# A change to a kernel

A Trainium2 kernel in Tile. Each change is traced through the code before it is run; then its result is given, and at the end why.

## The inputs

The reference program's inputs, by name, type and shape:

~~~text
x: float32 [1, 4096, 512]
ctx_1024: float32 [1, 3202, 512]
itok_BxS2_4_31999: int32 [1, 3202]
ctxb_2048x64: float32 [1, 3202, 64]
L0_xattn_A: float32 [64, 64]
L0_xattn_Bmat: float32 [512, 64]
L0_xattn_Cmat: float32 [64, 512]
L0_xattn_W_in: float32 [512, 512]
L0_xattn_b_in: float32 [512]
L0_xattn_W_qkv: float32 [1536, 512]
L0_xattn_b_qkv: float32 [1536]
L0_xattn_W_o: float32 [512, 512]
L0_xattn_b_o: float32 [512]
L0_xattn_W_prog: float32 [512, 64]
L0_xattn_b_prog: float32 [512]
L0_xattn_g1: float32 [512]
L0_xattn_beta1: float32 [512]
L0_xattn_g2: float32 [512]
L0_xattn_beta2: float32 [512]
~~~

## The kernel

This version passes the check below.

~~~python
from contextlib import ExitStack
import concourse.bass as bass
import concourse.tile as tile
from concourse import mybir
from concourse.masks import make_identity
from concourse._compat import with_exitstack
F32 = mybir.dt.float32
BF16 = mybir.dt.bfloat16
I32 = mybir.dt.int32
AF = mybir.ActivationFunctionType
ALU = mybir.AluOpType
AX = mybir.AxisListType
PSUM = bass.MemoryType.PSUM
DRAM = bass.MemoryType.DRAM
T, S2, H, NH, HD, NS = 4096, 3202, 512, 8, 64, 64
P = 128
NC = H // P
NCH = 26
CK = 124
NDC = NCH // 2
GC = 4
QB = 512
NQB = T // QB
NT = QB // P
QU = QB // 2
LAG = 2
EPS = 1e-5
L = 16
WARM = 8
NCK = T // L // 2
TOL = 2.0**-21
def keys(c):
    return CK if c < GC else CK - 1
def key0(c):
    return c * (CK - 1) + min(c, GC)
@with_exitstack
def xattn_ssm_kernel(
    ctx: ExitStack,
    tc: tile.TileContext,
    x: bass.AP,
    ctx_in: bass.AP,
    ctxb: bass.AP,
    at: bass.AP,
    bmat: bass.AP,
    cmat: bass.AP,
    w_in: bass.AP,
    b_in: bass.AP,
    wqkv_t: bass.AP,
    b_qkv: bass.AP,
    wo_t: bass.AP,
    b_o: bass.AP,
    wprog_t: bass.AP,
    b_prog: bass.AP,
    g1: bass.AP,
    beta1: bass.AP,
    g2: bass.AP,
    beta2: bass.AP,
    out: bass.AP,
):
    nc = tc.nc
    dram = ctx.enter_context(tc.tile_pool(name="dram", bufs=1, space=DRAM))
    x1d = dram.tile([T, H], F32, name="x1d")
    kd = dram.tile([NC, NDC, P, 2 * CK], F32, name="kd")
    vd = dram.tile([NC, NDC, CK, 2, P], F32, name="vd")
    const = ctx.enter_context(tc.tile_pool(name="const", bufs=1))
    u = const.tile([P, L, NCK], F32, name="u")
    ident = const.tile([P, P], F32, name="ident")
    make_identity(nc, ident)
    ones = const.tile([P, HD], F32, name="ones")
    nc.vector.memset(ones, 1.0)
    neg_half = const.tile([P, 1], F32, name="neg_half")
    nc.gpsimd.memset(neg_half, -0.5)
    sel = const.tile([4, 4, P], F32, name="sel")
    nc.vector.tensor_copy(sel, ident[:4, :4].unsqueeze(2).to_broadcast([4, 4, P]))
    g1s = const.tile([P, NC], F32, name="g1s")
    be1s = const.tile([P, NC], F32, name="be1s")
    g2s = const.tile([P, NC], F32, name="g2s")
    be2s = const.tile([P, NC], F32, name="be2s")
    bqkv = const.tile([P, 3 * NC], F32, name="bqkv")
    for t, src in ((g1s, g1), (be1s, beta1), (g2s, g2), (be2s, beta2), (bqkv, b_qkv)):
        nc.sync.dma_start(t, src)
    wc = const.tile([P, NC, NS], F32, name="wc")
    bu = const.tile([P, 1], F32, name="bu")
    rowb = const.tile([P, H], F32, name="rowb")
    modb = const.tile([P, H], F32, name="modb")
    a_t = const.tile([P, P], F32, name="a_t")
    nc.vector.memset(a_t, 0.0)
    actx = ctx.enter_context(ExitStack())
    kv = actx.enter_context(tc.tile_pool(name="kv", bufs=1))
    wq = kv.tile([P, NC, H], F32, name="wq")
    wo = kv.tile([P, NC, H], F32, name="wo")
    ln = actx.enter_context(tc.tile_pool(name="ln", bufs=2))
    def normalize(xt, n, name):
        st = ln.tile([P, nc.vector.BN_STATS_DIM], F32, tag="st", name=f"st_{name}")
        nc.vector.bn_stats(st[:n], xt[:n])
        mv = ln.tile([P, nc.vector.BN_AGGR_DIM], F32, tag="mv", name=f"mv_{name}")
        nc.vector.bn_aggr(mv[:n], st[:n])
        ve = ln.tile([P, 1], F32, tag="ve", name=f"ve_{name}")
        nc.gpsimd.tensor_scalar(ve[:n], mv[:n, 1:2], EPS, None, ALU.add)
        rstd = ln.tile([P, 1], F32, tag="rstd", name=f"rstd_{name}")
        nc.gpsimd.tensor_tensor(rstd[:n], ve[:n], neg_half[:n], ALU.pow)
        nmr = ln.tile([P, 1], F32, tag="nmr", name=f"nmr_{name}")
        nc.gpsimd.tensor_scalar(
            nmr[:n], mv[:n, 0:1], rstd[:n], -1.0, ALU.mult, ALU.mult
        )
        xh = ln.tile([P, H], F32, tag="xh", name=f"xh_{name}")
        nc.scalar.activation(
            xh[:n], xt[:n], AF.Identity, bias=nmr[:n], scale=rstd[:n]
        )
        return xh
    def transposed(pool, tag, dst, xh, n, name, copy):
        tp = pool.tile([P, NC, P], F32, tag=tag, name=f"tp_{name}")
        for c in range(NC):
            nc.tensor.transpose(
                tp[:, c, :n], xh[:n, c * P : (c + 1) * P], ident[:n, :n]
            )
        copy(dst, tp[:, :, :n])
    prep = ExitStack()
    kps = prep.enter_context(tc.tile_pool(name="kps", bufs=2, space=PSUM))
    wp = prep.enter_context(tc.tile_pool(name="wkv", bufs=1))
    cin = prep.enter_context(tc.tile_pool(name="cin", bufs=3))
    ctp = prep.enter_context(tc.tile_pool(name="cT", bufs=2))
    wk = wp.tile([P, NC, H], F32, name="wk")
    wv = wp.tile([P, NC, H], F32, name="wv")
    wsrc = wqkv_t.rearrange("(c p) o -> p c o", p=P)
    nc.scalar.dma_start(wk, wsrc[:, :, H : 2 * H])
    nc.scalar.dma_start(wv, wsrc[:, :, 2 * H : 3 * H])
    nc.scalar.dma_start(wq, wsrc[:, :, 0:H])
    nc.scalar.dma_start(wo, wo_t.rearrange("(c p) o -> p c o", p=P))
    bias = const.tile([P, 3 * NC], F32, name="bias")
    for k, w in ((1, wk), (2, wv), (0, wq)):
        pb = kps.tile([P, 512], F32, tag="t", name=f"pb_{k}")
        for o in range(NC):
            for i in range(NC):
                nc.tensor.matmul(
                    pb[:, o : o + 1],
                    w[:, i, o * P : (o + 1) * P],
                    be1s[:, i : i + 1],
                    start=(i == 0),
                    stop=(i == NC - 1),
                )
        nc.vector.tensor_tensor(
            bias[:, k * NC : (k + 1) * NC],
            pb[:, :NC],
            bqkv[:, k * NC : (k + 1) * NC],
            ALU.add,
        )
        for i in range(NC):
            nc.vector.tensor_scalar(
                w[:, i, :], w[:, i, :], g1s[:, i : i + 1], None, ALU.mult
            )
    nc.vector.tensor_scalar(bias[:, :NC], bias[:, :NC], HD**-0.5, None, ALU.mult)
    for g in range(0, NCH, GC):
        chunks = range(g, min(g + GC, NCH))
        k0 = key0(g)
        n_g = sum(keys(c) for c in chunks)
        ct = ctp.tile([P, NC, GC * CK], F32, tag="ct", name=f"ct_{g}")
        for c in chunks:
            n, o = keys(c), key0(c) - k0
            xt = cin.tile([CK, H], F32, tag="cx", name=f"cx_{c}")
            nc.sync.dma_start(xt[:n], ctx_in[key0(c) : key0(c) + n, :])
            xh = normalize(xt, n, f"c{c}")
            copy = nc.vector.tensor_copy if c % 2 else nc.scalar.copy
            transposed(kps, "t", ct[:, :, o : o + n], xh, n, f"c{c}", copy)
            pv = kps.tile([P, 512], F32, tag="v", name=f"pv_{c}")
            for i in range(NC):
                nc.tensor.matmul(
                    pv[:n, :H],
                    ct[:, i, o : o + n],
                    wv[:, i, :],
                    start=(i == 0),
                    stop=(i == NC - 1),
                )
            vs = cin.tile([CK, NC, P], F32, tag="vs", name=f"vs_{c}")
            nc.scalar.copy(vs[:n], pv[:n, :H])
            nc.sync.dma_start(
                vd[:, c // 2, :n, c % 2, :].rearrange("h p d -> p h d"), vs[:n]
            )
        for hp in range(NC):
            pk = kps.tile([P, 512], F32, tag="k", name=f"pk_{g}_{hp}", bufs=3)
            for i in range(NC):
                nc.tensor.matmul(
                    pk[:, :n_g],
                    wk[:, i, hp * P : (hp + 1) * P],
                    ct[:, i, :n_g],
                    start=(i == 0),
                    stop=(i == NC - 1),
                )
            ks = cin.tile([P, GC * CK], F32, tag="ks", name=f"ks_{g}_{hp}")
            nc.scalar.activation(
                ks[:, :n_g], pk[:, :n_g], AF.Identity, bias=bias[:, NC + hp : NC + hp + 1]
            )
            for c in chunks[::2]:
                n, o = 2 * keys(c), key0(c) - k0
                nc.sync.dma_start(kd[hp, c // 2, :, :n], ks[:, o : o + n])
    prep.close()
    ps_s = actx.enter_context(tc.tile_pool(name="ps_s", bufs=2, space=PSUM))
    ps_b = actx.enter_context(tc.tile_pool(name="ps_b", bufs=1, space=PSUM))
    ps_o = actx.enter_context(tc.tile_pool(name="ps_o", bufs=1, space=PSUM))
    ps_m = actx.enter_context(tc.tile_pool(name="ps_m", bufs=2, space=PSUM))
    with tc.tile_pool(name="prep", bufs=1) as pp:
        for k in (0, NS):
            nc.scalar.dma_start(a_t[k : k + NS, k : k + NS], at)
        win = pp.tile([P, NC, H], F32, name="win")
        nc.scalar.dma_start(win, w_in.rearrange("(c p) i -> p c i", p=P))
        bm = pp.tile([P, NC, NS], F32, name="bm")
        nc.scalar.dma_start(bm, bmat.rearrange("(c p) s -> p c s", p=P))
        bi = pp.tile([P, NC], F32, name="bi")
        nc.scalar.dma_start(bi, b_in)
        pb = ps_o.tile([P, 512], F32, tag="o", name="pb")
        for c in range(NC):
            nc.tensor.matmul(
                pb[:NS, 0:1], bm[:, c, :], bi[:, c : c + 1], start=(c == 0), stop=False
            )
        for i in range(NC):
            pw = ps_m.tile([P, 512], F32, tag="m", name=f"pw_{i}")
            for c in range(NC):
                nc.tensor.matmul(
                    pw[:, :NS],
                    win[:, c, i * P : (i + 1) * P],
                    bm[:, c, :],
                    start=(c == 0),
                    stop=(c == NC - 1),
                )
            nc.vector.tensor_copy(wc[:, i, :], pw[:, :NS])
        for i in range(NC):
            nc.tensor.matmul(
                pb[:NS, 0:1], wc[:, i, :], be2s[:, i : i + 1], start=False, stop=(i == NC - 1)
            )
        for k in (0, NS):
            nc.vector.tensor_copy(bu[k : k + NS], pb[:NS, 0:1])
        for i in range(NC):
            nc.vector.tensor_scalar(
                wc[:, i, :], wc[:, i, :], g2s[:, i : i + 1], None, ALU.mult
            )
        cb = pp.tile([CK, NCH, NS], F32, name="cb")
        a = GC * CK
        nc.scalar.dma_start(
            cb[:, :GC, :], ctxb[:a, :].rearrange("(c p) d -> p c d", p=CK)
        )
        nc.scalar.dma_start(
            cb[: CK - 1, GC:, :], ctxb[a:, :].rearrange("(c p) d -> p c d", p=CK - 1)
        )
        wp_t = pp.tile([NS, H], F32, name="wp_t")
        nc.scalar.dma_start(wp_t, wprog_t)
        bp = pp.tile([1, 2, H], F32, name="bp")
        nc.scalar.dma_start(bp[:, 0, :], b_prog)
        nc.scalar.dma_start(bp[:, 1, :], b_o.rearrange("(a h) -> a h", a=1))
        pm = ps_m.tile([P, 512], F32, tag="m", name="pm")
        for c in range(NCH):
            n = keys(c)
            nc.tensor.matmul(
                pm[:NS, 0:1],
                cb[:n, c, :],
                ones[:n, 0:1],
                start=(c == 0),
                stop=(c == NCH - 1),
            )
        mean = pp.tile([NS, 1], F32, name="mean")
        nc.vector.tensor_scalar(mean, pm[:NS, 0:1], 1.0 / S2, None, ALU.mult)
        ones_row = pp.tile([1, P], F32, name="ones_row")
        nc.vector.memset(ones_row, 1.0)
        def rows(dst, k, name, terms):
            pr = ps_m.tile([P, 512], F32, tag="m", name=f"pr_{name}")
            for i, (left, right) in enumerate(terms):
                nc.tensor.matmul(
                    pr[0:1, :], left, right, start=(i == 0), stop=(i == len(terms) - 1)
                )
            row = pp.tile([1, H], F32, name=f"row_{name}")
            nc.vector.tensor_tensor(row, pr[0:1, :], bp[:, k, :], ALU.add)
            pmod = ps_m.tile([P, 512], F32, tag="m", name=f"pmod_{name}")
            nc.tensor.matmul(pmod, ones_row, row, start=True, stop=True)
            nc.vector.tensor_copy(dst, pmod)
        rows(modb, 0, "mod", [(mean, wp_t)])
        rows(
            rowb,
            1,
            "o",
            [
                (bias[:, 2 * NC + c : 2 * NC + c + 1], wo[:, c, :])
                for c in range(NC)
            ],
        )
    kp = actx.enter_context(tc.tile_pool(name="kp", bufs=NDC + 3))
    sp_ = actx.enter_context(tc.tile_pool(name="sp_", bufs=NDC + LAG + 3))
    xp = actx.enter_context(tc.tile_pool(name="xp", bufs=2))
    xnp = actx.enter_context(tc.tile_pool(name="xnp", bufs=2))
    qp = actx.enter_context(tc.tile_pool(name="qp", bufs=6))
    accp = actx.enter_context(tc.tile_pool(name="accp", bufs=2))
    op = actx.enter_context(tc.tile_pool(name="op", bufs=6))
    small = actx.enter_context(tc.tile_pool(name="small", bufs=2))
    qt, o_t = {}, {}
    def queries(Q):
        xns = []
        for half in range(2):
            xn = xnp.tile([P, NC, QU], F32, tag="xn", name=f"xn_{Q}_{half}")
            xns.append(xn)
            for t in range(NT // 2):
                r = Q * QB + half * QU + t * P
                xt = xp.tile([P, H], F32, tag="x", name=f"x_{r}", bufs=3)
                nc.sync.dma_start(xt, x[r : r + P, :])
                xh = normalize(xt, P, f"x{r}")
                yield
                transposed(
                    ps_m, "m", xn[:, :, t * P : (t + 1) * P], xh, P, f"x{r}", nc.scalar.copy
                )
                yield
        for hp in range(NC):
            pq = ps_m.tile([P, 512], F32, tag="m", name=f"pq_{Q}_{hp}")
            for half in range(2):
                for i in range(NC):
                    nc.tensor.matmul(
                        pq[:, half * QU : (half + 1) * QU],
                        wq[:, i, hp * P : (hp + 1) * P],
                        xns[half][:, i, :],
                        start=(i == 0),
                        stop=(i == NC - 1),
                    )
            t = qp.tile([P, QB], F32, tag="q", name=f"q_{Q}_{hp}")
            nc.scalar.activation(
                t, pq, AF.Identity, bias=bias[:, hp : hp + 1], scale=HD**-0.5
            )
            qt[Q, hp] = t
            yield
    def scores(w, c):
        n, q = keys(2 * c), w["q"]
        s = ps_s.tile([P, 2, 2, QU], F32, tag="s", name=f"s_{w['name']}_{c}")
        for b in range(2):
            for a in range(2):
                r = slice(a * HD, (a + 1) * HD)
                nc.tensor.matmul(
                    s[:n, a, b, :],
                    w["k"][c][r, b * n : (b + 1) * n],
                    q[r],
                    start=True,
                    stop=True,
                )
        t = sp_.tile([CK, 2, 2, QU], F32, tag="s", name=f"p_{w['name']}_{c}")
        w["s"][c] = t
        nc.scalar.copy(t[:n], s[:n])
        if c == 0:
            w["top"] = accp.tile([CK, 2, 2, QU], F32, tag="top", name=f"top_{w['name']}")
            nc.vector.tensor_copy(w["top"][:n], s[:n])
        else:
            nc.vector.tensor_tensor(w["top"][:n], s[:n], w["top"][:n], ALU.max)
    def maximum(w):
        m = small.tile([P, 2, 2], F32, tag="m", name=f"m_{w['name']}")
        for t in range(2):
            tp = ps_m.tile([P, 2, 2, CK], F32, tag="m", name=f"tt_{w['name']}_{t}")
            for a in range(2):
                for b in range(2):
                    nc.tensor.transpose(
                        tp[:, a, b, :],
                        w["top"][:, a, b, t * P : (t + 1) * P],
                        ident[:CK, :CK],
                    )
            nc.vector.tensor_reduce(
                m[:, t, :], tp.rearrange("p a b k -> p a (b k)"), AX.X, ALU.max
            )
        yield
        tm = ps_m.tile([P, 512], F32, tag="m", name=f"tm_{w['name']}")
        nc.tensor.transpose(tm[:4, :P], m.rearrange("p t a -> p (t a)"), ident)
        mt = small.tile([4, P], F32, tag="mt", name=f"mt_{w['name']}")
        nc.scalar.copy(mt, tm[:4, :P])
        mb = ps_b.tile([P, 2, QU], F32, tag="b", name=f"mb_{w['name']}")
        w["mb"] = mb
        for t in range(2):
            for a in range(2):
                nc.tensor.matmul(
                    mb[:CK, a, t * P : (t + 1) * P],
                    sel[:, 2 * t + a, :CK],
                    mt,
                    start=True,
                    stop=True,
                )
    def weights(w, c):
        n, t = keys(2 * c), w["s"][c]
        nc.vector.tensor_tensor(
            t[:n],
            t[:n],
            w["mb"][:n].unsqueeze(2).to_broadcast([n, 2, 2, QU]),
            ALU.subtract,
        )
        w["exp"] = lambda: nc.scalar.activation(t[:n], t[:n], AF.Exp)
        def sums():
            if c == 0:
                w["acc"] = accp.tile(
                    [CK, 2, 2, QU], F32, tag="acc", name=f"acc_{w['name']}"
                )
                nc.gpsimd.tensor_copy(w["acc"][:n], t[:n])
            else:
                nc.gpsimd.tensor_tensor(w["acc"][:n], w["acc"][:n], t[:n], ALU.add)
        w["sums"] = sums
    def product(w, c):
        n, t = keys(2 * c), w["s"].pop(c)
        if c == 0:
            w["po"] = ps_o.tile([P, 2, QU], F32, tag="o", name=f"po_{w['name']}")
        for b in range(2):
            for a in range(2):
                nc.tensor.matmul(
                    w["po"][a * HD : (a + 1) * HD, 0, :],
                    vts[(*w["at"][:2], c)][:n, b, a * HD : (a + 1) * HD],
                    t[:n, a, b, :],
                    start=(c == 0 and b == 0),
                    stop=(c == NDC - 1 and b == 1),
                )
    def finish(w):
        Q, hp, half = w["at"]
        if half == 0:
            o_t[Q, hp] = op.tile([P, QB], F32, tag="o", name=f"o_{Q}_{hp}")
        o = o_t[Q, hp][:, half * QU : (half + 1) * QU]
        nc.scalar.copy(o, w["po"][:, 0, :])
        yield
        yield
        pd = ps_m.tile([P, 512], F32, tag="m", name=f"pd_{w['name']}")
        for b in range(2):
            for a in range(2):
                nc.tensor.matmul(
                    pd[a * HD : (a + 1) * HD, :QU],
                    ones[:CK],
                    w["acc"][:, a, b, :],
                    start=(b == 0),
                    stop=(b == 1),
                )
        rd = op.tile([P, QU], F32, tag="rd", name=f"rd_{w['name']}", bufs=2)
        for t in range(2):
            nc.vector.reciprocal(
                rd[:, t * P : (t + 1) * P], pd[:, t * P : (t + 1) * P]
            )
            yield
        nc.gpsimd.tensor_tensor(o, o, rd, ALU.mult)
        yield
    def project(Q):
        for t in range(NT):
            r = Q * QB + t * P
            xt = xp.tile([P, H], F32, tag="x", name=f"xr_{r}", bufs=3)
            nc.sync.dma_start(xt, x[r : r + P, :])
            nc.gpsimd.tensor_tensor(xt, xt, rowb, ALU.add)
            yield
            pa = ps_m.tile([P, H], F32, tag="m", name=f"pa_{r}")
            for c in range(NC):
                nc.tensor.matmul(
                    pa,
                    o_t[Q, c][:, t * P : (t + 1) * P],
                    wo[:, c, :],
                    start=(c == 0),
                    stop=(c == NC - 1),
                )
            x1 = xp.tile([P, H], F32, tag="x1", name=f"x1_{r}")
            nc.vector.tensor_tensor(x1, pa, xt, ALU.add)
            yield
            nc.gpsimd.tensor_tensor(xt, x1, modb, ALU.add)
            nc.sync.dma_start(x1d[r : r + P, :], xt)
            xh = normalize(x1, P, f"y{r}")
            yield
            xn = xp.tile([P, NC, P], F32, tag="xn2", name=f"xn2_{r}", bufs=1)
            transposed(ps_m, "m", xn, xh, P, f"y{r}", nc.scalar.copy)
            yield
            half, c0 = divmod(r // L, NCK)
            hs = slice(half * NS, (half + 1) * NS)
            pu = ps_m.tile([P, P], F32, tag="m", name=f"pu_{r}")
            for c in range(NC):
                nc.tensor.matmul(
                    pu[hs], wc[:, c, :], xn[:, c, :], start=(c == 0), stop=(c == NC - 1)
                )
            nc.vector.tensor_scalar(
                u[hs, :, c0 : c0 + P // L].rearrange("s j c -> s c j"),
                pu[hs].rearrange("s (c j) -> s c j", j=L),
                bu[hs],
                None,
                ALU.add,
            )
            yield
    units = [(Q, hp, half) for Q in range(NQB) for hp in range(NC) for half in range(2)]
    steps = [(i, c) for i in range(len(units)) for c in range(NDC)]
    ws, first, rest = {}, [], []
    def step():
        for g in (first, rest):
            if g:
                if next(g[0], "end") == "end":
                    g.pop(0)
                return
    for _ in queries(0):
        pass
    kts, vts = {}, {}
    def load_k(i, c):
        Q, hp, half = units[i]
        if half == 0:
            t = kp.tile([P, 2 * CK], F32, tag="k", name=f"k_{Q}_{hp}_{c}")
            n = 2 * keys(2 * c)
            nc.sync.dma_start(t[:, :n], kd[hp, c, :, :n])
            kts[Q, hp, c] = t
    def load_v(i, c):
        Q, hp, half = units[i]
        if half == 0:
            t = kp.tile([CK, 2, P], F32, tag="v", name=f"v_{Q}_{hp}_{c}")
            n = keys(2 * c)
            nc.sync.dma_start(t[:n], vd[hp, c, :n])
            vts[Q, hp, c] = t
    AHEAD = 2
    for g in range(AHEAD):
        load_k(*steps[g])
    for g in range(len(steps) + NDC + LAG + 1):
        if g + AHEAD < len(steps):
            load_k(*steps[g + AHEAD])
        if g < len(steps):
            i, c = steps[g]
            Q, hp, half = units[i]
            if c == 0:
                ws[i] = dict(
                    name=f"{Q}_{hp}_{half}", at=units[i], s={}, k={},
                    q=qt[Q, hp][:, half * QU : (half + 1) * QU],
                )
                if (hp, half) == (1, 0) and Q + 1 < NQB:
                    rest.append(queries(Q + 1))
            ws[i]["k"][c] = kts[Q, hp, c]
        b = g - NDC - LAG
        if 0 <= b + AHEAD < len(steps):
            load_v(*steps[b + AHEAD])
        if 0 <= b < len(steps):
            weights(ws[steps[b][0]], steps[b][1])
        if g < len(steps):
            scores(ws[i], c)
        if 0 <= b < len(steps):
            ws[steps[b][0]]["exp"]()
            ws[steps[b][0]]["sums"]()
        if 0 <= b - 1 < len(steps):
            j, d = steps[b - 1]
            product(ws[j], d)
            if d == NDC - 1:
                first.append(finish(ws[j]))
                if units[j][1:] == (NC - 1, 1):
                    rest.insert(0, project(units[j][0]))
        for back, start in ((1, True), (2, False)):
            if 0 <= g - back < len(steps) and steps[g - back][1] == NDC - 1:
                j = steps[g - back][0]
                if start:
                    ws[j]["max"] = maximum(ws[j])
                next(ws[j]["max"], None)
        step()
    while first or rest:
        step()
    actx.close()
    sp = ctx.enter_context(tc.tile_pool(name="sp", bufs=1))
    c2 = sp.tile([P, H], F32, name="c2")
    for k in (0, NS):
        nc.sync.dma_start(c2[k : k + NS], cmat)
    a_half = sp.tile([P, P], F32, name="a_half")
    nc.vector.tensor_scalar(a_half, a_t, 0.5, None, ALU.mult)
    c_half = sp.tile([P, H], F32, name="c_half")
    nc.vector.tensor_scalar(c_half, c2, 0.5, None, ALU.mult)
    thp = ctx.enter_context(tc.tile_pool(name="thp", bufs=2))
    yp = ctx.enter_context(tc.tile_pool(name="yp", bufs=3))
    ps_z = ctx.enter_context(tc.tile_pool(name="ps_z", bufs=5, space=PSUM))
    ps_y = ctx.enter_context(tc.tile_pool(name="ps_y", bufs=3, space=PSUM))
    us = sp.tile([P, NCK], F32, name="us")
    nc.vector.memset(us[:, 0:1], 0.0)
    nc.vector.tensor_copy(us[:, 1:], u[:, L - 1, : NCK - 1])
    nc.vector.tensor_copy(us[NS:, 0:1], u[:NS, L - 1, NCK - 1 :])
    he = [sp.tile([P, NCK], F32, name=f"he{i}") for i in range(2)]
    h = sp.tile([P, L, NCK], F32, name="h")
    ok = sp.tile([P, NCK], F32, name="ok")
    def move(dst, t):
        nc.vector.tensor_copy(dst[:, 1:], t[:, : NCK - 1])
        nc.vector.tensor_copy(dst[NS:, 0:1], t[:NS, NCK - 1 :])
    def sweep(first, start, name, each=None):
        banks = {}
        for j in range(first, L):
            q = j // 4
            if q not in banks:
                z = ps_z.tile([P, 4, NCK], F32, tag="z", name=f"z_{name}_{q}")
                if q:
                    nc.tensor.matmul(
                        z, a_t, u[:, 4 * q - 1 : 4 * q + 3, :], start=True, stop=True
                    )
                else:
                    nc.tensor.matmul(z[:, 0, :], a_t, us, start=True, stop=True)
                    nc.tensor.matmul(
                        z[:, 1:, :], a_t, u[:, :3, :], start=False, stop=True,
                        skip_group_check=True,
                    )
                banks[q] = z
            zj = banks[q][:, j % 4, :]
            before = h[:, j - 1, :] if j > first else start
            if before is not None:
                nc.tensor.matmul(
                    zj, a_half, before, start=False, stop=True, skip_group_check=True
                )
            th = thp.tile([P, NCK], F32, tag="th", name=f"th_{name}_{j}")
            nc.scalar.activation(th, zj, AF.Tanh, scale=0.5)
            nc.vector.scalar_tensor_tensor(h[:, j, :], th, 1.0, zj, ALU.add, ALU.mult)
            if each is not None:
                each(j)
    x1r = x1d.rearrange("(v c j) o -> v j c o", v=2, j=L)
    outr = out.rearrange("(v c j) o -> v j c o", v=2, j=L)
    def output(j, name):
        for v in range(2):
            s = slice(v * NS, (v + 1) * NS)
            xr = yp.tile([P, H], F32, tag=f"xr{v}", name=f"xr_{name}_{j}_{v}")
            nc.sync.dma_start(xr, x1r[v, j])
            py = ps_y.tile([P, H], F32, tag="y", name=f"py_{name}_{j}_{v}")
            nc.tensor.matmul(py, h[s, j, :], c_half[s], start=True, stop=False)
            nc.tensor.matmul(py, u[s, j, :], c2[s], start=False, stop=True)
            y = yp.tile([P, H], F32, tag=f"y{v}", name=f"y_{name}_{j}_{v}")
            nc.vector.tensor_tensor(y, py, xr, ALU.add)
            nc.scalar.dma_start(outr[v, j], y)
    for t in he:
        nc.vector.memset(t[:, 0:1], 0.0)
    sweep(L - WARM, None, "a")
    move(he[0], h[:, L - 1, :])
    sweep(0, he[0], "b")
    move(he[1], h[:, L - 1, :])
    sweep(0, he[1], "c", each=lambda j: output(j, "c"))
    top = sp.tile([P, 1], F32, name="top")
    nc.vector.tensor_reduce(
        top, h[:, L - 1, :], AX.X, ALU.max, apply_absolute_value=True
    )
    nc.vector.tensor_scalar(top, top, TOL, None, ALU.mult)
    df = sp.tile([P, NCK], F32, name="df")
    move(he[0], h[:, L - 1, :])
    nc.vector.tensor_tensor(df, he[0], he[1], ALU.subtract)
    nc.vector.tensor_scalar(ok, df, top, None, ALU.is_le)
    nc.vector.tensor_scalar(df, df, -1.0, None, ALU.mult)
    nc.vector.tensor_scalar(df, df, top, None, ALU.is_le)
    nc.vector.tensor_tensor(ok, ok, df, ALU.mult)
    bad = sp.tile([P, 1], F32, name="bad")
    nc.vector.tensor_reduce(bad, ok, AX.X, ALU.add, negate=True)
    nc.vector.tensor_scalar(bad, bad, float(NCK), None, ALU.add)
    pbad = ps_y.tile([P, H], F32, tag="y", name="pbad")
    nc.tensor.matmul(pbad[0:1, 0:1], bad, ones[:, 0:1], start=True, stop=True)
    nbad = sp.tile([1, 1], I32, name="nbad")
    nc.vector.tensor_copy(nbad, pbad[0:1, 0:1])
    n = nc.values_load(nbad[0:1, 0:1], min_val=0, max_val=P * NCK)
    with tc.If(n > 0):
        with tc.For_i(0, 2 * NCK, 1):
            sweep(0, he[0], "r")
            move(he[0], h[:, L - 1, :])
        for j in range(L):
            output(j, "r")
def _columns(a):
    return a.reshape(-1, P).T
_L = "L0_xattn_"
_INS = [
    ("x", lambda a: a[0]),
    ("ctx_1024", lambda a: a[0]),
    ("ctxb_2048x64", lambda a: a[0]),
    (_L + "A", lambda a: a.T),
    (_L + "Bmat", None),
    (_L + "Cmat", None),
    (_L + "W_in", None),
    (_L + "b_in", _columns),
    (_L + "W_qkv", lambda a: a.T),
    (_L + "b_qkv", _columns),
    (_L + "W_o", lambda a: a.T),
    (_L + "b_o", None),
    (_L + "W_prog", lambda a: a.T),
    (_L + "b_prog", lambda a: a.reshape(1, -1)),
    (_L + "g1", _columns),
    (_L + "beta1", _columns),
    (_L + "g2", _columns),
    (_L + "beta2", _columns),
]
def kernel(**inputs):
    import numpy as _np
    import concourse.bacc as _bacc
    import concourse.tile as _tile
    from concourse import mybir as _mybir
    from concourse.bass_utils import run_bass_kernel_spmd as _run
    nc = _bacc.Bacc("TRN2", target_bir_lowering=False, num_devices=1)
    arrays, args = {}, []
    for name, lay in _INS:
        a = _np.asarray(inputs[name])
        a = _np.ascontiguousarray(lay(a) if lay else a)
        arrays[f"in_{name}_dram"] = a
        args.append(
            nc.dram_tensor(
                f"in_{name}_dram", a.shape, _mybir.dt.from_np(a.dtype), kind="ExternalInput"
            ).ap()
        )
    args.append(nc.dram_tensor("out_dram", (T, H), F32, kind="ExternalOutput").ap())
    with _tile.TileContext(nc) as tc:
        xattn_ssm_kernel(tc, *args)
    r = _run(nc, [arrays], core_ids=[0])
    return r.results[0]["out_dram"].reshape(1, T, H)
~~~

## The check

Each version is built for the chip and then run in the instruction-level simulator with its race detector on. The run must end, and the outputs must be finite and agree with the reference within bounds. A version can fail by a data race, a semaphore race, a deadlock, NaN or inf, wrong values, a read of memory that it has not written, or a refusal by the build. The simulator fills memory that was never written with NaN and refuses most reads of bytes that still belong to an earlier tile. Tile gives a tile its slot at its first write; tiles of one tag take their slots in the order in which the code first writes them, while other ready work may be reordered; a deadlock over slots is found when the kernel is built.

## Change 1, to the kernel above

~~~diff
--- before.py
+++ after.py
@@ -70,8 +70,6 @@
     nc.vector.memset(ones, 1.0)
     neg_half = const.tile([P, 1], F32, name="neg_half")
     nc.gpsimd.memset(neg_half, -0.5)
-    sel = const.tile([4, 4, P], F32, name="sel")
-    nc.vector.tensor_copy(sel, ident[:4, :4].unsqueeze(2).to_broadcast([4, 4, P]))
     g1s = const.tile([P, NC], F32, name="g1s")
     be1s = const.tile([P, NC], F32, name="be1s")
     g2s = const.tile([P, NC], F32, name="g2s")
@@ -90,7 +88,7 @@
     wq = kv.tile([P, NC, H], F32, name="wq")
     wo = kv.tile([P, NC, H], F32, name="wo")
     ln = actx.enter_context(tc.tile_pool(name="ln", bufs=2))
-    def normalize(xt, n, name):
+    def normalize(xt, n, name, later=False):
         st = ln.tile([P, nc.vector.BN_STATS_DIM], F32, tag="st", name=f"st_{name}")
         nc.vector.bn_stats(st[:n], xt[:n])
         mv = ln.tile([P, nc.vector.BN_AGGR_DIM], F32, tag="mv", name=f"mv_{name}")
@@ -103,11 +101,13 @@
         nc.gpsimd.tensor_scalar(
             nmr[:n], mv[:n, 0:1], rstd[:n], -1.0, ALU.mult, ALU.mult
         )
-        xh = ln.tile([P, H], F32, tag="xh", name=f"xh_{name}")
-        nc.scalar.activation(
-            xh[:n], xt[:n], AF.Identity, bias=nmr[:n], scale=rstd[:n]
-        )
-        return xh
+        def scaled():
+            xh = ln.tile([P, H], F32, tag="xh", name=f"xh_{name}")
+            nc.scalar.activation(
+                xh[:n], xt[:n], AF.Identity, bias=nmr[:n], scale=rstd[:n]
+            )
+            return xh
+        return scaled if later else scaled()
     def transposed(pool, tag, dst, xh, n, name, copy):
         tp = pool.tile([P, NC, P], F32, tag=tag, name=f"tp_{name}")
         for c in range(NC):
@@ -281,7 +281,7 @@
                 for c in range(NC)
             ],
         )
-    kp = actx.enter_context(tc.tile_pool(name="kp", bufs=NDC + 3))
+    kp = actx.enter_context(tc.tile_pool(name="kp", bufs=NDC + 4))
     sp_ = actx.enter_context(tc.tile_pool(name="sp_", bufs=NDC + LAG + 3))
     xp = actx.enter_context(tc.tile_pool(name="xp", bufs=2))
     xnp = actx.enter_context(tc.tile_pool(name="xnp", bufs=2))
@@ -299,7 +299,10 @@
                 r = Q * QB + half * QU + t * P
                 xt = xp.tile([P, H], F32, tag="x", name=f"x_{r}", bufs=3)
                 nc.sync.dma_start(xt, x[r : r + P, :])
-                xh = normalize(xt, P, f"x{r}")
+                yield
+                scaled = normalize(xt, P, f"x{r}", later=True)
+                yield
+                xh = scaled()
                 yield
                 transposed(
                     ps_m, "m", xn[:, :, t * P : (t + 1) * P], xh, P, f"x{r}", nc.scalar.copy
@@ -330,14 +333,17 @@
                 r = slice(a * HD, (a + 1) * HD)
                 nc.tensor.matmul(
                     s[:n, a, b, :],
-                    w["k"][c][r, b * n : (b + 1) * n],
+                    kts[(*w["at"][:2], c)][r, b * n : (b + 1) * n],
                     q[r],
                     start=True,
                     stop=True,
                 )
         t = sp_.tile([CK, 2, 2, QU], F32, tag="s", name=f"p_{w['name']}_{c}")
         w["s"][c] = t
+        w["ps"] = s
         nc.scalar.copy(t[:n], s[:n])
+    def running(w, c):
+        n, s = keys(2 * c), w["ps"]
         if c == 0:
             w["top"] = accp.tile([CK, 2, 2, QU], F32, tag="top", name=f"top_{w['name']}")
             nc.vector.tensor_copy(w["top"][:n], s[:n])
@@ -345,8 +351,10 @@
             nc.vector.tensor_tensor(w["top"][:n], s[:n], w["top"][:n], ALU.max)
     def maximum(w):
         m = small.tile([P, 2, 2], F32, tag="m", name=f"m_{w['name']}")
+        tps = []
         for t in range(2):
             tp = ps_m.tile([P, 2, 2, CK], F32, tag="m", name=f"tt_{w['name']}_{t}")
+            tps.append(tp)
             for a in range(2):
                 for b in range(2):
                     nc.tensor.transpose(
@@ -354,26 +362,22 @@
                         w["top"][:, a, b, t * P : (t + 1) * P],
                         ident[:CK, :CK],
                     )
+        yield
+        for t in range(2):
             nc.vector.tensor_reduce(
-                m[:, t, :], tp.rearrange("p a b k -> p a (b k)"), AX.X, ALU.max
+                m[:, t, :], tps[t].rearrange("p a b k -> p a (b k)"), AX.X, ALU.max
             )
         yield
-        tm = ps_m.tile([P, 512], F32, tag="m", name=f"tm_{w['name']}")
-        nc.tensor.transpose(tm[:4, :P], m.rearrange("p t a -> p (t a)"), ident)
-        mt = small.tile([4, P], F32, tag="mt", name=f"mt_{w['name']}")
-        nc.scalar.copy(mt, tm[:4, :P])
         mb = ps_b.tile([P, 2, QU], F32, tag="b", name=f"mb_{w['name']}")
         w["mb"] = mb
         for t in range(2):
             for a in range(2):
-                nc.tensor.matmul(
+                nc.tensor.transpose(
                     mb[:CK, a, t * P : (t + 1) * P],
-                    sel[:, 2 * t + a, :CK],
-                    mt,
-                    start=True,
-                    stop=True,
-                )
-    def weights(w, c):
+                    m[:, t, a : a + 1].to_broadcast([P, CK]),
+                    ident,
+                )
+    def subtract(w, c):
         n, t = keys(2 * c), w["s"][c]
         nc.vector.tensor_tensor(
             t[:n],
@@ -381,16 +385,14 @@
             w["mb"][:n].unsqueeze(2).to_broadcast([n, 2, 2, QU]),
             ALU.subtract,
         )
-        w["exp"] = lambda: nc.scalar.activation(t[:n], t[:n], AF.Exp)
-        def sums():
-            if c == 0:
-                w["acc"] = accp.tile(
-                    [CK, 2, 2, QU], F32, tag="acc", name=f"acc_{w['name']}"
-                )
-                nc.gpsimd.tensor_copy(w["acc"][:n], t[:n])
-            else:
-                nc.gpsimd.tensor_tensor(w["acc"][:n], w["acc"][:n], t[:n], ALU.add)
-        w["sums"] = sums
+    def weights(w, c):
+        n, t = keys(2 * c), w["s"][c]
+        nc.scalar.activation(t[:n], t[:n], AF.Exp)
+        if c == 0:
+            w["acc"] = accp.tile([CK, 2, 2, QU], F32, tag="acc", name=f"acc_{w['name']}")
+            nc.gpsimd.tensor_copy(w["acc"][:n], t[:n])
+        else:
+            nc.gpsimd.tensor_tensor(w["acc"][:n], w["acc"][:n], t[:n], ALU.add)
     def product(w, c):
         n, t = keys(2 * c), w["s"].pop(c)
         if c == 0:
@@ -413,28 +415,36 @@
         yield
         yield
         pd = ps_m.tile([P, 512], F32, tag="m", name=f"pd_{w['name']}")
-        for b in range(2):
+        for t in range(2):
             for a in range(2):
-                nc.tensor.matmul(
-                    pd[a * HD : (a + 1) * HD, :QU],
-                    ones[:CK],
-                    w["acc"][:, a, b, :],
-                    start=(b == 0),
-                    stop=(b == 1),
-                )
-        rd = op.tile([P, QU], F32, tag="rd", name=f"rd_{w['name']}", bufs=2)
+                for b in range(2):
+                    nc.tensor.matmul(
+                        pd[:, 2 * t + a : 2 * t + a + 1],
+                        w["acc"][:, a, b, t * P : (t + 1) * P],
+                        ones[:CK, 0:1],
+                        start=(b == 0),
+                        stop=(b == 1),
+                    )
+        rd = small.tile([P, 2, 2], F32, tag="rd", name=f"rd_{w['name']}")
+        nc.vector.reciprocal(rd.rearrange("p t a -> p (t a)"), pd[:, :4])
+        wide = op.tile([P, 2, 2, HD], F32, tag="rd", name=f"wide_{w['name']}", bufs=2)
+        nc.scalar.copy(wide, rd.unsqueeze(3).to_broadcast([P, 2, 2, HD]))
+        yield
+        rb = ps_m.tile([P, 512], F32, tag="m", name=f"rb_{w['name']}")
         for t in range(2):
-            nc.vector.reciprocal(
-                rd[:, t * P : (t + 1) * P], pd[:, t * P : (t + 1) * P]
-            )
-            yield
-        nc.gpsimd.tensor_tensor(o, o, rd, ALU.mult)
+            nc.tensor.transpose(
+                rb[:, t * P : (t + 1) * P],
+                wide[:, t].rearrange("p a d -> p (a d)"),
+                ident,
+            )
+        nc.vector.tensor_tensor(o, o, rb[:, :QU], ALU.mult)
         yield
     def project(Q):
         for t in range(NT):
             r = Q * QB + t * P
             xt = xp.tile([P, H], F32, tag="x", name=f"xr_{r}", bufs=3)
             nc.sync.dma_start(xt, x[r : r + P, :])
+            yield
             nc.gpsimd.tensor_tensor(xt, xt, rowb, ALU.add)
             yield
             pa = ps_m.tile([P, H], F32, tag="m", name=f"pa_{r}")
@@ -448,11 +458,12 @@
                 )
             x1 = xp.tile([P, H], F32, tag="x1", name=f"x1_{r}")
             nc.vector.tensor_tensor(x1, pa, xt, ALU.add)
+            scaled = normalize(x1, P, f"y{r}", later=True)
+            nc.gpsimd.tensor_tensor(xt, x1, modb, ALU.add)
             yield
-            nc.gpsimd.tensor_tensor(xt, x1, modb, ALU.add)
+            xh = scaled()
+            yield
             nc.sync.dma_start(x1d[r : r + P, :], xt)
-            xh = normalize(x1, P, f"y{r}")
-            yield
             xn = xp.tile([P, NC, P], F32, tag="xn2", name=f"xn2_{r}", bufs=1)
             transposed(ps_m, "m", xn, xh, P, f"y{r}", nc.scalar.copy)
             yield
@@ -471,17 +482,6 @@
                 ALU.add,
             )
             yield
-    units = [(Q, hp, half) for Q in range(NQB) for hp in range(NC) for half in range(2)]
-    steps = [(i, c) for i in range(len(units)) for c in range(NDC)]
-    ws, first, rest = {}, [], []
-    def step():
-        for g in (first, rest):
-            if g:
-                if next(g[0], "end") == "end":
-                    g.pop(0)
-                return
-    for _ in queries(0):
-        pass
     kts, vts = {}, {}
     def load_k(i, c):
         Q, hp, half = units[i]
@@ -497,49 +497,63 @@
             n = keys(2 * c)
             nc.sync.dma_start(t[:n], vd[hp, c, :n])
             vts[Q, hp, c] = t
-    AHEAD = 2
-    for g in range(AHEAD):
-        load_k(*steps[g])
-    for g in range(len(steps) + NDC + LAG + 1):
-        if g + AHEAD < len(steps):
-            load_k(*steps[g + AHEAD])
-        if g < len(steps):
-            i, c = steps[g]
-            Q, hp, half = units[i]
-            if c == 0:
-                ws[i] = dict(
-                    name=f"{Q}_{hp}_{half}", at=units[i], s={}, k={},
-                    q=qt[Q, hp][:, half * QU : (half + 1) * QU],
-                )
-                if (hp, half) == (1, 0) and Q + 1 < NQB:
-                    rest.append(queries(Q + 1))
-            ws[i]["k"][c] = kts[Q, hp, c]
-        b = g - NDC - LAG
-        if 0 <= b + AHEAD < len(steps):
-            load_v(*steps[b + AHEAD])
-        if 0 <= b < len(steps):
-            weights(ws[steps[b][0]], steps[b][1])
-        if g < len(steps):
-            scores(ws[i], c)
-        if 0 <= b < len(steps):
-            ws[steps[b][0]]["exp"]()
-            ws[steps[b][0]]["sums"]()
-        if 0 <= b - 1 < len(steps):
-            j, d = steps[b - 1]
-            product(ws[j], d)
-            if d == NDC - 1:
-                first.append(finish(ws[j]))
-                if units[j][1:] == (NC - 1, 1):
-                    rest.insert(0, project(units[j][0]))
-        for back, start in ((1, True), (2, False)):
-            if 0 <= g - back < len(steps) and steps[g - back][1] == NDC - 1:
-                j = steps[g - back][0]
-                if start:
-                    ws[j]["max"] = maximum(ws[j])
-                next(ws[j]["max"], None)
-        step()
-    while first or rest:
-        step()
+    units = [(Q, hp, half) for Q in range(NQB) for hp in range(NC) for half in range(2)]
+    steps = [(i, c) for i in range(len(units)) for c in range(NDC)]
+    AHEAD = 3
+    ws, first, rest = {}, [], []
+    def at(k):
+        if 0 <= k < len(steps):
+            return ws[steps[k][0]], steps[k][1]
+    def background():
+        for g in (first, rest):
+            if g and next(g[0], "end") == "end":
+                g.pop(0)
+    for _ in queries(0):
+        pass
+    with tc.manual_schedule():
+        for g in range(AHEAD):
+            load_k(*steps[g])
+        for g in range(len(steps) + NDC + LAG + 1):
+            b = g - NDC - LAG
+            if g + AHEAD < len(steps):
+                load_k(*steps[g + AHEAD])
+            if 0 <= b + AHEAD < len(steps):
+                load_v(*steps[b + AHEAD])
+            if g < len(steps):
+                i, c = steps[g]
+                Q, hp, half = units[i]
+                if c == 0:
+                    ws[i] = dict(
+                        name=f"{Q}_{hp}_{half}", at=units[i], s={},
+                        q=qt[Q, hp][:, half * QU : (half + 1) * QU],
+                    )
+                    if (hp, half) == (1, 1) and Q + 1 < NQB:
+                        rest.append(queries(Q + 1))
+            now, prev, sub, mul = at(g), at(g - 1), at(b), at(b - 1)
+            if prev:
+                running(*prev)
+            if now:
+                scores(*now)
+            ends = {k: at(g - k)[0] for k in (1, 2, 3) if at(g - k) and at(g - k)[1] == NDC - 1}
+            if 3 in ends:
+                next(ends[3]["max"], None)
+            if sub:
+                subtract(*sub)
+                weights(*sub)
+            if 2 in ends:
+                next(ends[2]["max"])
+            if mul:
+                product(*mul)
+                if mul[1] == NDC - 1:
+                    first.append(finish(mul[0]))
+                    if mul[0]["at"][1:] == (NC - 1, 1):
+                        rest.insert(0, project(mul[0]["at"][0]))
+            background()
+            if 1 in ends:
+                ends[1]["max"] = maximum(ends[1])
+                next(ends[1]["max"])
+        while first or rest:
+            background()
     actx.close()
     sp = ctx.enter_context(tc.tile_pool(name="sp", bufs=1))
     c2 = sp.tile([P, H], F32, name="c2")
~~~

### Trace

1. Hunks in order.
 - `sel` goes (const, [4, 4, 128] fp32, 2048 B per partition).
 - `normalize` gains `later`; the write of `xh` (tag `xh`, 2 slots) may be delayed.
 - `kp` goes from 16 to 17 slots for each of tags `k` and `v`.
 - `queries` gets two more yields per tile.
 - `scores` reads `kts` directly; `running` is split off and uses `w["ps"]`.
 - `maximum` has three parts; `mb` is filled by transposes of a broadcast of `m`; tag `mt` goes.
 - `weights` splits into `subtract` and `weights`.
 - `finish` takes column sums into `pd[:, :4]`, then small tile `rd`, `wide` (tag `rd`), and `rb` (tag `m`).
 - `project` moves its normalize, `modb` add and x1d store.
 - The driver sits under `tc.manual_schedule()`, with AHEAD 3 and a `background` that advances both lists.

2. Space. Growth: one `k` slot of 2*124*4 = 992 B, one `v` slot of 1024 B, and small `rd` at 16 B twice before padding. Removed: `sel` 2048 B and `mt` 512 B twice. `wide` is 2*2*64*4 = 1024 B, the old size of tag `rd`. The sum falls. PSUM pools are untouched: 2*2 + 1 + 1 + 2 = 8 banks. Closed.

3. Removed names. `sel` was read only in `maximum`, whose reading lines go. `w["k"]`, `w["exp"]` and `w["sums"]` lose both writers and readers. `kts, vts` are assigned before the loop, and `scores` runs only inside it. No dangling name.

4. Loads. The prologue calls `load_k` for steps 0, 1, 2; trip g=0 loads step 3, and `scores` at g reads step g. For V, b = g-15, so step 0 loads at g=12 (b=-3) and `product` first reads it at g=16. For slots: K tile c of head pair p is loaded at 26p+c-3 and last read at 26p+13+c. The next pair starts loading at 26p+23, when chunks 0 to 9 are finished with. At most about 13 of 17 are live. V shifts the same span by 15 or 16 trips. Every earlier reader precedes the reuse in code order.

5. Does `running` see the right scores? Trip g calls `running(*prev)` before `scores(*now)`, so `w["ps"]` still names step g-1. At a unit change, prev has a different `w`. `ps_s` has two slots: trip g writes the slot of step g-2, whose `nc.scalar.copy` came at g-2 and `running` at g-1. The last trip needing `running` is g = len(steps), within the range. Closed.

6. The `sp_` slots number 13+2+3 = 18. Step k is written at g=k and last read by `product` at g=k+16. At `scores` of trip g, tiles g-16 to g are live: 17. The slot reused is that of g-18, finished at g-2. No cycle.

7. The maximum of unit i; its last step is 13i+12. At trip 13i+13 `running` finishes `top`, and the end of that trip does `maximum`'s transposes. Trip 13i+14 reduces, and trip 13i+15 writes `mb`. `subtract` for c=0 has b=13i, which is g=13i+15, and comes after `next(ends[3]["max"], None)` in that trip. The previous unit's last `subtract` is at 13i+14, so the single `ps_b` slot is free. There are two yields, so the first two `next` calls return and the third has a default.

8. Two `tps` tiles fill both `ps_m` slots across a trip boundary. Can another `m` tile come between? `background()` runs before `maximum` in trip 13i+13; in trip 13i+14 the reduce precedes `background()`. `scores`, `subtract`, `weights` and `product` use none of that tag. Do generators hold such a tile over a yield? `pd`, `rb`, `pa`, `pu`, `pq` and each `tp` are read before the next yield. So no slot wait points forward.

9. The new transpose: input `m[:, t, a : a + 1].to_broadcast([P, CK])` is [128, 124], identity [128, 128], output `mb[:CK, a, ...]` [124, 128] fp32. Row k, column p is m[p, t, a] for every k, which is what `sel` selected. The Trainium skill's TensorE page gives out = in.T @ identity. Step 0 lies on the free dimension only, with partitions still from dim 0. It states no ban on a repeated element in a read. `subtract` reads rows below n, at most 124. Closed.

10. `finish`: `pd[:, 2t+a]` sums acc[k, a, b, tP+p] over k and b, giving query p. K is 124, and `acc` was written on all 124 rows at c=0, since `keys(0)` = 124. Each group runs start at b=0 and add at b=1 with no other group open. The Trainium skill's PSUM page says that a start clears bits over the bank, not data, so finished columns keep their sums. `wide[p, t, a, d]` transposes to row a*64+d, column tP+p, the layout of `o`. The multiply moved from GpSimd to VectorE, which may read PSUM; only one input, `rb`, is there.

11. Timing of `finish`. `product` of the last chunk is at 13i+28; the same trip's `background` copies `po`, before the next unit's product at 13i+29. `pd` reads `acc` at 13i+30; that `acc` slot is rewritten at 13i+41. A unit's `finish` takes five trips of 13, so `first` never queues up.

12. Both lists now advance each trip. Does `project` read `o_t` before it is normalized? With g0 the trip of the last product, `project` does `pa` for t=0 at g0+2, while `finish` multiplies at g0+3. But t=0 reads columns 0:128, half 0, finished 13 trips earlier; half 1 begins at t=2, six trips per tile later: g0+14. The order holds by a margin of eleven trips.

13. Background length: `project` takes 25 trips and `queries` 21. `project(Q-1)` starts at 104Q+15 and ends about 104Q+39; `queries(Q)`'s successor is appended at 104Q+39 and ends near 104Q+60, before unit 8(Q+1) needs `qt` at 104Q+104. The six `q` slots: the third new tile reuses head 0, the fourth head 1, last read at 104Q+51; the new tiles come near 104Q+57. The six `o` slots: at 104(Q+1)+28 one new tile joins four, the next only at +54, after `project`'s last `pa` near +35.

14. `project` data. x1 = pa + xt, then `xt` becomes x1 + modb, then the store is issued two yields later with `xt` unchanged. `normalize(..., later=True)` computes statistics first, and `scaled` writes `xh` one trip later. Only `rest[0]` uses `ln`, so its two slots are not crossed. Tag `x` has 3 slots with one generator active.

15. Loop end: the last g is len+15, so b-1 reaches len-1 and every product runs. `while first or rest` drains within the block. The final `project` reaches t=2 well after the last `finish`.

16. Weighing. What `tc.manual_schedule()` does is not printed; if it keeps code order, steps 4 to 13 show that each slot reuse follows its last reader, and Tile still supplies the semaphores. The riskiest new access is the pair `tps` holding both `ps_m` banks over a trip, closed by `next(ends[2]["max"])` standing before `background()`. No fault was found; the forecast is a pass.

Verdict before the run: it passes the check (chance of passing: 85 in 100).

### Result

The version passed the check. It also gave the right result on a Trainium2 chip.

## Why change 1 passed

A near version deadlocked:

~~~text
DeadlockException: Deadlock detected!
Tile q_1_3_2084 (needed by I-2085, InstActivation from kernel.py::323) is waiting for a slot of tag 'q' of pool 'qp' (bufs=6); all of that tag's slots are held by q_0_1_1415, q_0_2_1426, q_0_3_1437, q_1_0_1983, q_1_1_2024, q_1_2_2056.
Tile v_0_1_9_2359 (needed by I-2360, InstDMACopy from kernel.py::498) is waiting for a slot of tag 'v' of pool 'kp' (bufs=17); all of that tag's slots are held by v_0_0_10_1773, v_0_0_11_1802, v_0_0_12_1823, v_0_0_5_1665, v_0_0_6_1684, v_0_0_7_1711, v_0_0_8_1730, v_0_0_9_1753, v_0_1_0_2167, v_0_1_1_2184, v_0_1_2_2212, v_0_1_3_2232, v_0_1_4_2256, v_0_1_5_2274, v_0_1_6_2304, v_0_1_7_2325, v_0_1_8_2342.
[cut]
~~~

From that version to this one:

~~~diff
--- before.py
+++ after.py
@@ -528,5 +528,5 @@
                         q=qt[Q, hp][:, half * QU : (half + 1) * QU],
                     )
-                    if (hp, half) == (0, 1) and Q + 1 < NQB:
+                    if (hp, half) == (1, 1) and Q + 1 < NQB:
                         rest.append(queries(Q + 1))
             now, prev, sub, mul = at(g), at(g - 1), at(b), at(b - 1)
~~~

The riskiest place is tag `q` of `qp`, 6 slots for four head tiles per block. Live are q_0_0 to q_0_3; q_1_0 and q_1_1 take the spare slots, q_1_2 takes that of q_0_0, and q_1_3 needs that of q_0_1. `scores` reads q_0_1 in units 2 and 3, until g=51.

`queries` has 16 yields before its first `pq`, so q_1_3 is written in its 20th call. With `(hp, half) == (1, 1)` the generator joins at g=39 and that call falls at g=58. For later blocks `project` ends at 104Q+39, so it falls at 104Q+59, still after 104Q+51.

With `(0, 1)` the generator joins at g=13 and the call falls at g=32. q_1_2, at g=31, is safe, since q_0_0 is last read at 25. The message shows this: q_1_3 waits while q_0_1 is held. The `v` line likely follows: the exp of trip 33 stands behind that activation in code order, so the product at 34 never frees v_0_0_5, the oldest `v` tile held.

The deciding rule, that a tile waits for a slot whose last reader must not itself be held up behind that tile's first write in the order, comes from the code and the message. That `tc.manual_schedule()` keeps code order is likely, as its body is not printed.

The trace in hindsight. The forecast was right. Step 13 decided it: new `q` tiles "near 104Q+57" against head 1 "last read at 104Q+51"; recounted, they come at 55 to 58 for Q=0 and 104Q+56 to 104Q+59 later. Step 16 made its verdict conditional on `tc.manual_schedule()` keeping code order, which is not printed. It named the `tps` pair as riskiest, while the near run broke on `q`, which step 13 had closed. The pass settles that the build accepts the broadcast transpose of step 9, and the chip result that it gives right values there.

To carry over. When background work is moved to another trip under a fixed order, count the generator's yields to the trip of each new tile's first write and compare it with the last read of the tile whose slot it must take.
